# A change to a kernel

A Trainium2 kernel in raw Bass. Each change is traced through the code before it is run; then its result is given, and at the end why.

## The inputs

From the reference program:

~~~python
kernel_name = 'mk_macaron_d1_jaxref_r8_90a7e0'
_drawn_inputs = setup_inputs
def setup_inputs(seed: int=0):
    np.random.seed(seed)
    _w = jnp.asarray
    def _L0_attn_setup():
        import jax, jax.numpy as jnp
        import numpy as np
        N_HEAD = 16
        EPS = 1e-05
        ROPE_BASE = 10000.0
        key = jax.random.key(seed)
        ks = jax.random.split(key, 6)
        B, T, C = (2, 256, 128)
        s = 0.02
        return {'x': jax.random.normal(ks[0], (B, T, C), dtype=jnp.float32), 'wq': jax.random.normal(ks[1], (C, C), dtype=jnp.float32) * s, 'wk': jax.random.normal(ks[2], (C, C), dtype=jnp.float32) * s, 'wv': jax.random.normal(ks[3], (C, C), dtype=jnp.float32) * s, 'wproj': jax.random.normal(ks[4], (C, C), dtype=jnp.float32) * s, 'g_rms': jnp.ones((C // N_HEAD,), dtype=jnp.float32)}
    _L0_attn_in = _L0_attn_setup()
    def _L0_ffn_setup():
        import jax, jax.numpy as jnp
        import numpy as np
        D_MODEL, D_FF, N_EXP = (128, 512, 8)
        key = jax.random.key(seed)
        ks = jax.random.split(key, 8)
        s = lambda fan_in: 1.0 / np.sqrt(fan_in)
        x = jax.random.normal(ks[0], (4, 256, D_MODEL), dtype=jnp.float32)
        Wr = jax.random.uniform(ks[1], (N_EXP, D_MODEL), jnp.float32, -s(D_MODEL), s(D_MODEL))
        br = jax.random.uniform(ks[2], (N_EXP,), jnp.float32, -s(D_MODEL), s(D_MODEL))
        W1 = jax.random.uniform(ks[3], (N_EXP, D_FF, D_MODEL), jnp.float32, -s(D_MODEL), s(D_MODEL))
        b1 = jax.random.uniform(ks[4], (N_EXP, D_FF), jnp.float32, -s(D_MODEL), s(D_MODEL))
        W2 = jax.random.uniform(ks[5], (N_EXP, D_MODEL, D_FF), jnp.float32, -s(D_FF), s(D_FF))
        b2 = jax.random.uniform(ks[6], (N_EXP, D_MODEL), jnp.float32, -s(D_FF), s(D_FF))
        return {'x': x, 'Wr': Wr, 'br': br, 'W1': W1, 'b1': b1, 'W2': W2, 'b2': b2}
    _L0_ffn_in = _L0_ffn_setup()
    _d = {'L0_attn_x': _L0_attn_in['x'], 'L0_attn_wq': _L0_attn_in['wq'], 'L0_attn_wk': _L0_attn_in['wk'], 'L0_attn_wv': _L0_attn_in['wv'], 'L0_attn_wproj': _L0_attn_in['wproj'], 'L0_attn_g_rms': _L0_attn_in['g_rms'], 'L0_ffn_Wr': _L0_ffn_in['Wr'], 'L0_ffn_br': _L0_ffn_in['br'], 'L0_ffn_W1': _L0_ffn_in['W1'], 'L0_ffn_b1': _L0_ffn_in['b1'], 'L0_ffn_W2': _L0_ffn_in['W2'], 'L0_ffn_b2': _L0_ffn_in['b2']}
    _x0 = _d['L0_attn_x']
    _d['L0_attn_x'] = jax.random.normal(jax.random.fold_in(jax.random.key(seed), 1), (16, 256, 128), dtype=_x0.dtype)
    del _x0
    return _d
def setup_inputs(seed=0):
    import zlib
    import numpy as np
    out = dict(_drawn_inputs(seed))
    spreads = {'L0_attn_g_rms': (1.0, 0.6)}
    factors = {'L0_attn_wq': 6.196, 'L0_attn_wk': 8.0, 'L0_attn_wv': 5.443, 'L0_attn_wproj': 5.307}
    for name, (base, spread) in spreads.items():
        noise = np.random.default_rng([zlib.crc32(name.encode()), seed]).standard_normal(out[name].shape)
        drawn = base * np.exp(spread * noise) if base else spread * noise
        out[name] = jnp.asarray(drawn.astype(out[name].dtype))
    for name, factor in factors.items():
        out[name] = (out[name] * factor).astype(out[name].dtype)
    return out
~~~

## The kernel

This version passes the check below. Parts that the changes do not touch are left out, as marked.

~~~python
import concourse.bass as bass
from concourse import mybir
from contextlib import ExitStack
import numpy as np
P = 128
SEQ_TILES = 2
N_SEQ = 16
N_TILES = N_SEQ * SEQ_TILES
T = SEQ_TILES * P
N_HEAD = 16
HD = P // N_HEAD
N_EXP = 8
# ... lines 13 to 15 left out
S_TILES = N_TILES + N_EXP - 1
N_PAIR = N_TILES // 2
CH = 4
N_CHUNK = N_TILES // CH
GH = 4
N_GRP = N_HEAD // GH
R_XS = 15
# ... lines 23 to 26 left out
SPLIT = 3 * HD
R_QK = 8
R_V = 5
MAX_LEAD = 6
# ... lines 31 to 54 left out
N_LOT = 1 + N_CHUNK
ROW = P + 3
ROW_STEP = P + 16
# ... lines 58 to 85 left out
def program(nc, x, wqkvT, wpT, g_rms, wrT, br, w1T, b1, w2T, b2,
# ... lines 87 to 90 left out
    rows = nc.dram_tensor("rows", [N_TILES * P, ROW_STEP], F32).ap()
    slots = nc.dram_tensor("slots", [N_EXP * CAP + P, ROW], F32).ap()
# ... lines 93 to 96 left out
    row_tiles = rows.rearrange("(j p) d -> p j d", p=P)
    ctx = ExitStack()
    with ctx:
        def sb(name, shape, dt=F32):
            return ctx.enter_context(nc.sbuf_tensor(name, shape, dt))
# ... lines 102 to 108 left out
        Sent = sb("Sent", [P, ROW])
# ... lines 110 to 121 left out
        I = sb("I", [P, P])
        Before = sb("Before", [P, P])
        Ahead = sb("Ahead", [P, P], BF16)
        Ones = sb("Ones", [P, P], BF16)
        Ranks32 = sb("Ranks32", [P, 2, S_TILES], BF16)
        Fresh = sb("Fresh", [P, N_EXP, N_TILES], BF16)
        Rank = sb("Rank", [P, N_EXP])
        Start = sb("Start", [P, S_TILES])
        Region = sb("Region", [P, N_EXP])
        G8 = sb("G8", [P, HD])
        Cos = sb("Cos", [P, SEQ_TILES, HD])
        Sin = sb("Sin", [P, SEQ_TILES, HD])
        RopeA = sb("RopeA", [P, SEQ_TILES, 2, HD])
        RopeB = sb("RopeB", [P, SEQ_TILES, 2, HD])
        St = sb("St", [P, N_TILES, 6])
        Mean = sb("Mean", [P, N_TILES])
        Dm = sb("Dm", [P, N_TILES])
        Var = sb("Var", [P, N_TILES])
        LnVar = sb("LnVar", [P, N_TILES])
        Std = sb("Std", [P, N_TILES])
        XnT = sb("XnT", [P, 2, T])
        Lg = sb("Lg", [P, N_TILES, N_EXP])
        HotE = sb("HotE", [P, N_EXP, N_TILES])
        SeenE = sb("SeenE", [P, N_EXP, N_TILES], BF16)
        Hot, Seen = (e_major[:].rearrange("p e j -> p j e") for e_major in (HotE, SeenE))
        Mx = sb("Mx", [P, N_TILES])
        OneCol = sb("OneCol", [P, N_TILES])
        Base = sb("Base", [P, N_EXP])
        Pad = sb("Pad", [P, N_EXP])
        PadI = sb("PadI", [P, N_EXP], I32)
        End = sb("End", [P, N_EXP])
        Pads = sb("Pads", [P, 3, N_EXP])
        PadsI = sb("PadsI", [P, 3, N_EXP], I32)
        Ends = sb("Ends", [P, 3, N_EXP])
        Jump = sb("Jump", [P, 2, N_EXP])
        Limit = sb("Limit", [P, N_EXP])
        Bases = sb("Bases", [P, 3, N_EXP])
        SlotF = sb("SlotF", [P, N_TILES])
        SlotI = sb("SlotI", [P, N_TILES], I32)
        ExpC = sb("ExpC", [P, S_TILES, N_EXP])
        ExpF = sb("ExpF", [P, S_TILES])
        ExpI = sb("ExpI", [P, S_TILES], I32)
        Exp2I = sb("Exp2I", [P, S_TILES], I32)
        OffF = sb("OffF", [P, S_TILES])
        OffI = sb("OffI", [P, S_TILES], I32)
        Counts = sb("Counts", [P, N_EXP])
        SentI = sb("SentI", [P, N_EXP], I32)
        Gap = sb("Gap", [P, N_EXP])
        Done = sb("Done", [P, N_EXP + 1])
        Run = sb("Run", [P, len(ROUTE_LOTS), N_EXP], BF16)
        Place = sb("Place", [P, N_TILES, N_EXP])
        Mod = sb("Mod", [P, N_TILES], I32)
        Div = sb("Div", [P, N_TILES], I32)
        ModF = sb("ModF", [P, N_TILES], BF16)
        DivF = sb("DivF", [P, N_TILES], BF16)
        Col = sb("Col", [P, P, 2], BF16)
        Tile = sb("Tile", [P, S_TILES, 2], BF16)
        FromEnd = sb("FromEnd", [P, N_TILES], BF16)
        Row = sb("Row", [P, 1])
        AtCol = sb("AtCol", [P, N_PAIR, P, 2], BF16)
        AtTile = sb("AtTile", [P, N_PAIR, S_TILES, 2], BF16)
        ExpC2 = AtTile[:].rearrange("p b t i -> p (b t i)")[:, 0:S_TILES * 3 * N_EXP].rearrange("p (t x) -> p t x", x=3 * N_EXP)
        Ids = sb("Ids", [P, N_PAIR, 2, S_TILES, 2], BF16)
        TokF = sb("TokF", [P, S_TILES])
# ... lines 186 to 194 stand in the diff
        Bs = sb("Bs", [P, 2, FC])
        HsT = sb("HsT", [P, 2, FC, P])
        Ys = sb("Ys", [P, R_YS, P])
        QkRaw = sb("QkRaw", [P, 2, SEQ_TILES, 2 * P + N_EXP])
        Vg = sb("Vg", [P, R_V, SEQ_TILES, N_GRP, GH * 32 + HD + 1])
        Sq = sb("Sq", [P, 2, 2, SEQ_TILES, P])
        LgT = Sq[:].rearrange("p u q t d -> p u (q t d)")
        Ss = sb("Ss", [P, 2, SEQ_TILES * 2 * N_HEAD])
        Rr = sb("Rr", [P, 2, SEQ_TILES * 2 * N_HEAD])
        Rot = sb("Rot", [P, 2, 2, SEQ_TILES, P])
        RotB = sb("RotB", [P, 2, SEQ_TILES, P])
        Rn = sb("Rn", [P, 2, SEQ_TILES * 2 * N_HEAD, HD])
        Zero = sb("Zero", [P, HD])
        HL = sb("HL", [P, 2, 2, SEQ_TILES, N_HEAD, 4, HD], F32R)
        QkT = sb("QkT", [P, R_QK, 2, T], F32R)
        Smax = sb("Smax", [P, 2, SEQ_TILES, P])
        NmaxT = sb("NmaxT", [P, 2, T], F32R)
        YuT = sb("YuT", [P, N_GRP, T])
        B2row = YuT[0:1].rearrange("p g t -> p (g t)")
        Rden = sb("Rden", [P, SEQ_TILES * N_HEAD // 2, 2])
        Yn = sb("Yn", [P, SEQ_TILES, P])
        Far, After = Yn[:, 0, :].rearrange("p (j e) -> p j e", e=N_EXP), Yn[:, 1, 0:P // 2].bitcast(BF16)
        YnT = sb("YnT", [P, T])
        NotBefore = YnT[:, 0:P]
        PS = pb("PS", [P, 8, 512])
        x_in = [sem(f"x_in{c}") for c in range(N_CHUNK)]
        turn_in = sem("turn_in")
        route_in = sem("route_in")
        b1_in = sem("b1_in")
        w1_in = sem("w1_in")
        w2_in = sem("w2_in")
        b2_in = sem("b2_in")
        rope_in = sem("rope_in")
        lgT_ps = sem("lgT_ps")
        lgT_ready = sem("lgT_ready")
        wp_in = sem("wp_in")
        step_done = sem("step_done")
        stats_done = sem("stats_done")
        tables_ready = sem("tables_ready")
        ln_var = sem("ln_var")
        ln_log = sem("ln_log")
        ln_rstd = sem("ln_rstd")
        ln_shift = sem("ln_shift")
        wr_sum = sem("wr_sum")
        unit_ready = sem("unit_ready")
        wr_centred = sem("wr_centred")
        wpT_ps = sem("wpT_ps")
        wpT_ready = sem("wpT_ready")
        wpr_ps = sem("wpr_ps")
        wpr_ready = sem("wpr_ready")
        std_ready = sem("std_ready")
        logit_in = sem("logit_in")
        xr_ready = sem("xr_ready")
        x2_in = [sem(f"x2_in{u}") for u in range(R_X2)]
        sent_out = sem("sent_out")
        sent_ready = sem("sent_ready")
        lot_out = [sem(f"lot_out{i}") for i in range(len(ROUTE_LOTS))]
        lot_ready = sem("lot_ready")
        lg_terms = sem("lg_terms")
        lg_ready = sem("lg_ready")
        offs_ready = sem("offs_ready")
# ... lines 256 to 272 left out
        xs_in = [sem(f"xs_in{u}") for u in range(R_XS)]
        ws_ready = sem("ws_ready")
        xsT_ps = sem("xsT_ps")
        xsT_ready = sem("xsT_ready")
        bs_ready = sem("bs_ready")
        xb_ready = sem("xb_ready")
        h_ps = sem("h_ps")
        hA_ready = sem("hA_ready")
        hB_ready = sem("hB_ready")
        y_ps = sem("y_ps")
        y_ready = sem("y_ready")
        copied = sem("copied")
        y_kept = [sem(f"y_kept{u}") for u in range(R_YS)]
        y_out = [sem(f"y_out{u}") for u in range(R_YS)]
        mid_in = [None] + [sem(f"mid_in{i}") for i in range(1, N_LOT + 1)]
        lot_stats = sem("lot_stats")
        lot_terms = sem("lot_terms")
        xn_seq = sem("xn_seq")
        filled6 = sem("filled6")
        emptied6 = sem("emptied6")
        filled7 = sem("filled7")
        emptied7 = sem("emptied7")
        qkT_ps = sem("qkT_ps")
        qkT_ready = sem("qkT_ready")
        ss_sum = sem("ss_sum")
        ss_ready = sem("ss_ready")
        ln_ready = sem("ln_ready")
        rr_ready = sem("rr_ready")
        rot_terms = sem("rot_terms")
        rot_ready = sem("rot_ready")
        rn_ready = sem("rn_ready")
        hi_ready = sem("hi_ready")
        hl_ready = sem("hl_ready")
        max_in = [sem(f"max_in{u}") for u in range(R_QK)]
        smax_ps = sem("smax_ps")
        smax_ready = sem("smax_ready")
        score_ps = sem("score_ps")
        exp_ready = sem("exp_ready")
        rden_ready = sem("rden_ready")
        const_done = sem("const_done")
        block = ctx.enter_context(nc.Block())
        N_ALL = N_SEQ * N_GRP
        N_CONST = 20
        END = N_ALL + 5
        LOT = [None, slice(0, 2), slice(2, CH)] + [slice(CH * c, CH * c + CH) for c in range(1, N_CHUNK)]
        LN = [slice(0, N_TILES)] + LOT[1:] + [slice(a, b) for a, b in ROUTE_LOTS]
        STATS_AT = {(-3, 1)[c - 2] if c < 4 else 8 * c - 26: c + 2 for c in range(2, N_CHUNK)}
        ROOT_AT = {(-2, 2)[c - 2]: c + 2 for c in range(2, 4)}
        ROOT_BETWEEN = {8 * c - 22: c + 2 for c in range(4, N_CHUNK)}
        POOL_LOTS = 6
        GATHER_AT = {}
        for j in range(GROUPS[1], N_TILES):
            GATHER_AT.setdefault(GATHER_STEP[j - GROUPS[1]], []).append(j)
        def lot(j):
            return 1 if j < 2 else 2 + j // CH if j >= CH else 2
        B2_BANKS = 0, 1
        TURN_BANKS, LGT_BANKS, LG_BANKS = (0, 1, 4), (2, 3), (6, 5)
        COL_TILES = N_TILES // 4
        HIGH, LOW = ((0, slice(0, 3, 2)), (1, slice(0, 2))), ((0, 1), (1, 2))
        def group(m):
            return 0 <= m < N_ALL
# ... lines 334 to 341 stand in the diff
        where, used = {}, {6: 0, 7: 0}
        def use(bank, *key):
            used[bank] += 1
            where[key] = bank, used[bank]
        def late(n):
            return 0 <= n and group(n + QKT_LEAD)
        for n in range(FIRST, END):
            swap = late(n) and n % 2 == 0
            if group(n - 1) and n % 2 == 0:
                use(6, "yu", n // 2 - 1)
            for what, lead in (("yb", -5), ("nmaxT", 2), ("proj", -8)):
                if seq(n, lead) >= 0:
                    use(6 if swap else 7, what, seq(n, lead))
            if seq(n, -7) >= 0 or seq(n, 17) >= 0:
                use(7, "turn", n)
            if group(n + QKT_LEAD) and n < 0:
                use(7, "qkT", n + QKT_LEAD)
            for what, lead in (("qkv0", 16), ("qkv1", 14)):
                if seq(n, lead) >= 0:
                    use(7 if swap else 6, what, seq(n, lead))
            if n in RANK_AT:
                use(6, "rank", RANK_AT[n])
        use(7, "rank", len(ROUTE_LOTS) - 1)
        def bank_of(*key):
            return where[key][0]
        def filled(*key):
            return FILLED[where[key][0]], where[key][1]
        def emptied(*key):
            return EMPTIED[where[key][0]], where[key][1]
        def free(*key):
            return EMPTIED[where[key][0]], where[key][1] - 1
        def qkT_bank(m):
            return 7 if m < QKT_LEAD else max_bank(m - 1, 0)
        def qkT_turned(m):
            return filled("qkT", m) if m < QKT_LEAD else (qkT_ps, m - QKT_LEAD + 1)
        def qkT_copied(m):
            return emptied("qkT", m) if m < QKT_LEAD else (qkT_ready, m - QKT_LEAD + 1)
        def norm_seq(n, ahead=0):
            b = [b for b in range(N_SEQ) if n == N_GRP * b - (11 if b < 3 else 10) - ahead]
            return b[0] if b else -1
        def rank_bank(i):
            return bank_of("rank", i)
        def xt_bank(n):
            return n % 2 if n < SINGLE else 0
        def y_bank(n):
            return 6 + n % 2 if n < SINGLE else 1
        def tile_expert(k, t):
            return (Exp2I if k and t >= FULL else ExpI)[0:1, t:t + 1]
        def h_bank(n):
            return 4 if tail(n) else 2 + 2 * (n % 2)
        def relus(n):
            return n - min(max(n - TAIL_TILE, 0), S_TILES - TAIL_TILE)
        def tail(n):
            return TAIL_TILE <= n < S_TILES
        def count(first, n, u):
            return len([t for t in range(first, n + 1) if t % R_YS == u])
        @block.sync
        def _(sp):
            for dst, src in ((I, ident), (Wr, wrT)):
                sp.dma_start(dst[:], src).then_inc(turn_in, 16)
            for c in range(N_CHUNK):
# ... lines 403 to 413 left out
            for c in range(N_CHUNK):
# ... lines 415 to 419 left out
            def maxima_rows(b):
                sp.wait_ge(*emptied("nmaxT", b))
                for g in range(N_GRP):
                    sp.dma_start(QkT[SPLIT:P:32, (N_GRP * b + g) % R_QK, 0, :].bitcast(F32),
                                 NmaxT[g:P:32, b % 2, :].bitcast(F32)).then_inc(max_in[(N_GRP * b + g) % R_QK], 16)
            def late_loads():
# ... lines 426 to 429 left out
                for g in range(N_GRP):
                    for h in range(GH):
                        at = 2 * GH * HD * (g // 2) + 2 * HD * h + HD * (g % 2)
                        sp.dma_start(Wp[at:at + HD, 0:P], wpT[HD * (GH * g + h):HD * (GH * g + h + 1), :]).then_inc(wp_in, 16)
                sp.dma_start(slots[N_EXP * CAP:N_EXP * CAP + P, :], Sent[:]).then_inc(sent_out, 16)
            for s in range(S_TILES):
                sp.wait_ge(y_ready, s + 1)
# ... lines 437 to 474 left out
        def _(pool):
            nc.gpsimd.iota(Col[:], [[1, P], [0, 2]], channel_multiplier=0, allow_small_or_imprecise_dtypes=True).then_inc(const_done, 1)
            nc.gpsimd.iota(Tile[:], [[1, S_TILES], [0, 2]], channel_multiplier=0, allow_small_or_imprecise_dtypes=True).then_inc(const_done, 1)
            nc.gpsimd.memset(XX[:, :, ROW:ROW_STEP], 0.0).then_inc(const_done, 1)
# ... lines 479 to 488 left out
            nc.gpsimd.memset(Vg[:].rearrange("p u t k c -> p (u t k) c")[:, :, 0:GH * 32]
# ... lines 490 to 505 left out
            def gather(t):
                u = t % R_XS
                if t >= R_XS:
                    pool.wait_ge(y_ready, t - R_XS + 1)
                pool.indirect_dma_start(
                    Xs[:, u, 0:P + 2], None, rows,
# ... lines 512 to 516 left out
            def place(i, j):
                if j == ROUTE_LOTS[i][0]:
                    pool.wait_ge(lot_ready, i + 1)
                pool.indirect_dma_start(
                    slots, bass.IndirectOffsetOnAxis(ap=SlotI[:, j:j + 1], axis=0),
                    XX[:, j, 0:ROW], None,
                    bounds_check=N_EXP * CAP - 1, oob_is_err=False).then_inc(lot_out[i], 16)
            def scatter(t):
                n = S_TILES + t
                pool.wait_ge(y_ready, n + 1)
# ... lines 527 to 538 left out
            def lot_layernorm(i):
# ... lines 540 to 544 left out
                else:
                    pool.wait_ge(stats_done, N_CHUNK + r.stop // SEQ_TILES)
# ... lines 547 to 557 left out
            def rope(b, tt):
# ... lines 559 to 564 left out
                heads = QkRaw[:, u, tt, 0:2 * P].rearrange("p (q h d) -> p q h d", q=2, d=HD)
                nc.gpsimd.tensor_tensor(Rot[:, u, :, tt, :].rearrange("p q (h d) -> p q h d", d=HD), heads,
# ... lines 567 to 569 left out
                for a, c in ((0, half), (half, 0)):
                    last = nc.gpsimd.tensor_tensor(swapped[:, :, :, a:a + half], heads[:, :, :, c:c + half],
# ... lines 572 to 582 left out
            def split(b):
# ... lines 584 to 586 left out
                if b >= 2:
                    pool.wait_ge(*qkT_turned(N_GRP * (b - 2) + N_GRP - 1))
# ... lines 589 to 602 left out
            def lot_logits(i):
                r = slice(*ROUTE_LOTS[i])
# ... lines 605 to 612 left out
            def step(n):
                if n in DRAIN_AT:
                    nc.gpsimd.drain()
                for k, j in enumerate(STORE_AT.get(n, ())):
                    pool.wait_ge(exp_ready, 2 * n + k)
# ... lines 618 to 633 left out
            nc.gpsimd.memset(Xs, 0.0).then_inc(const_done, 1)
            pool.wait_ge(const_done, N_CONST + 1)
            pool.wait_ge(rows_out, 16 * N_CHUNK)
# ... lines 637 to 640 left out
            for t in range(S_TILES):
                pool.wait_ge(y_ready, t + 1)
# ... lines 643 to 671 left out
        def _(pe):
# ... lines 673 to 679 left out
            def logits(r):
                pe.wait_ge(xnT_ready, CH * (r + 1))
                for i in range(CH):
                    last = nc.tensor.matmul(PS[32 * i:32 * i + 32, LGT_BANKS[r], :], Wr32[:], XT[:, CH * r + i, :],
# ... lines 684 to 690 left out
            def totals():
# ... lines 692 to 697 left out
                for at, ahead, own in ((4, first, second), (5, second, every)):
                    nc.tensor.matmul(PS[:, 3, at * N_EXP:(at + 1) * N_EXP], After, ahead, start=True, stop=False)
                    last = nc.tensor.matmul(PS[:, 3, at * N_EXP:(at + 1) * N_EXP], Ahead[:], own, start=False, stop=True)
# ... lines 701 to 720 left out
            def experts(k):
# ... lines 722 to 743 left out
                def down(t):
# ... lines 745 to 750 left out
                    if n >= SINGLE:
                        pe.wait_ge(y_ready, n)
                    elif n >= 2:
                        pe.wait_ge(y_ready, n - 1)
# ... lines 755 to 775 left out
                    if t + 1 < S_TILES:
                        x_transpose(t + 1)
                    if t >= 1:
                        down(t - 1)
                    if not k:
                        if t == WP_TURN:
                            wp_turn()
                        if t == WP_ROUTER:
                            wp_router()
                        for n in RAMP_PE.get(t, ()):
                            step(n)
            def fill_const(count):
                for _ in range(count):
                    nc.tensor.matmul(PS[:, 7, :], Col[:, :, 0], Col[:].rearrange("p c i -> p (c i)").unsqueeze(1).to_broadcast([P, 2, 2 * P]),
                                     start=True, stop=True)
            def project_qkv(b, tt):
                if tt == 0:
                    pe.wait_ge(*emptied("turn", N_GRP * b - 17))
                pe.wait_ge(*free(f"qkv{tt}", b))
                nc.tensor.matmul(PS[:, bank_of(f"qkv{tt}", b), 0:3 * P + N_EXP], XnT[:, b % 2, tt * P:(tt + 1) * P], Wqkv[:],
                                 start=True, stop=True).then_inc(filled(f"qkv{tt}", b)[0], 1)
            def qk_transpose(m):
                b, g = divmod(m, N_GRP)
                u = b % 2
                heads = slice(GH * g, GH * (g + 1))
                if g == 0:
                    pe.wait_ge(hl_ready, b + 1)
                if m >= QKT_LEAD:
                    pe.wait_ge(smax_ready, 2 * (m - 1) + 1)
                else:
                    pe.wait_ge(*free("qkT", m))
                for qk in range(2):
                    for tt in range(SEQ_TILES):
                        v = HL[:, u, qk, tt, heads].bitcast(F32).rearrange("p h s d -> p (h s d)")
                        last = nc.tensor.transpose(PS[:, qkT_bank(m), qk * T + tt * P:qk * T + (tt + 1) * P], v, I[:])
                last.then_inc(qkT_turned(m)[0], 1)
            def max_scores(m, pair):
                if pair == 0:
                    pe.wait_ge(*qkT_copied(m))
                if pair == 0 and m:
                    pe.wait_ge(smax_ready, 2 * m)
                if pair == 0 and m == 0:
                    pe.wait_ge(hA_ready, TAIL_TILE)
                    pe.wait_ge(hB_ready, relus(TAIL_TILE))
                if pair == 1 and group(m - MAX_LEAD):
                    pe.wait_ge(exp_ready, 2 * (m - MAX_LEAD) + 1)
                elif pair == 1:
                    pe.wait_ge(smax_ready, 2 * m + 1)
                for tt in range(SEQ_TILES):
                    for h in (2 * pair, 2 * pair + 1):
                        rows = slice(32 * h, 32 * h + SPLIT)
                        last = nc.tensor.matmul(PS[:, max_bank(m, pair) + h % 2, tt * T:(tt + 1) * T],
                                                QkT[rows, m % R_QK, 0, tt * P:(tt + 1) * P],
                                                QkT[rows, m % R_QK, 1, :], start=True, stop=True)
                last.then_inc(smax_ps, 1)
            def max_transpose(b):
                pe.wait_ge(smax_ready, 2 * N_GRP * (b + 1))
                for tt in range(SEQ_TILES):
                    last = nc.tensor.transpose(PS[:, bank_of("nmaxT", b), tt * P:(tt + 1) * P], Smax[:, b % 2, tt, :], I[:])
                last.then_inc(filled("nmaxT", b)[0], 1)
            def scores(m):
                b, g = divmod(m, N_GRP)
# ... lines 838 to 852 stand in the diff
                        pe.wait_ge(exp_ready, 2 * m + 2)
                if m % 2 == 0:
                    pe.wait_ge(*free("yu", m // 2))
                weights = Vg[:, b % R_V].rearrange("p t k c -> p t (k c)")
# ... lines 857 to 863 stand in the diff
            def y_transpose(b):
                pe.wait_ge(*emptied("yu", 2 * b + 1))
                for tt in range(SEQ_TILES):
                    for p in range(2):
                        at = (2 * tt + p) * P
                        last = nc.tensor.transpose(PS[:, bank_of("yb", b), at:at + P], YuT[:, (2 * b + p) % N_GRP, tt * P:(tt + 1) * P], I[:])
                last.then_inc(filled("yb", b)[0], 1)
            def turn(n):
                b, c = seq(n, -7), seq(n, 17)
                if c == 0:
                    pe.wait_ge(wpr_ready, 1)
                if b >= 0:
                    pe.wait_ge(*emptied("yb", b))
                    for tt in range(SEQ_TILES):
                        last = nc.tensor.transpose(PS[:, 7, tt * P:(tt + 1) * P], Yn[:, tt, :], I[:])
                if c >= 0:
                    pe.wait_ge(xn_seq, c + 1)
                    for tt in range(SEQ_TILES):
                        last = nc.tensor.transpose(PS[:, 7, T + tt * P:T + (tt + 1) * P], XN[:, SEQ_TILES * (c % 2) + tt, :], I[:])
                last.then_inc(filled7, 1)
            def project(b):
                pe.wait_ge(*emptied("turn", N_GRP * b + 7))
                for tt in range(SEQ_TILES):
                    last = nc.tensor.matmul(PS[:, bank_of("proj", b), tt * (P + N_EXP):(tt + 1) * (P + N_EXP)], YnT[:, tt * P:(tt + 1) * P], Wp[:],
                                            start=True, stop=True)
                last.then_inc(filled("proj", b)[0], 1)
            def wp_turn():
                pe.wait_ge(wp_in, 16 * N_HEAD)
                pe.wait_ge(y_ready, SINGLE)
                nc.tensor.transpose(PS[:, 7, 0:P], Wp[:, 0:P], I[:]).then_inc(wpT_ps, 1)
            def wp_router():
                pe.wait_ge(rope_in, 16 * 5)
                pe.wait_ge(wr_centred, 2)
                pe.wait_ge(wpT_ready, 1)
                nc.tensor.matmul(PS[:, 7, P:P + N_EXP], WpT[:], WrC, start=True, stop=True).then_inc(wpr_ps, 1)
            def small(n):
                for key in (("yb", seq(n, -5)), ("nmaxT", seq(n, 2)), ("proj", seq(n, -8)), ("turn", n)):
                    if key in where:
                        pe.wait_ge(*free(*key))
                        break
                if seq(n, -5) >= 0:
                    y_transpose(seq(n, -5))
                if seq(n, 2) >= 0:
                    max_transpose(seq(n, 2))
                if seq(n, -8) >= 0:
                    project(seq(n, -8))
                if ("turn", n) in where:
                    turn(n)
            def step(n):
                if group(n):
                    scores(n)
                if n in RANK_AT:
                    rank(RANK_AT[n])
                if n == 0:
                    pe.wait_ge(y_ready, S_TILES)
                if group(n + MAX_LEAD) and n >= 0:
                    max_scores(n + MAX_LEAD, 0)
                if n < 0 or not group(n + QKT_LEAD):
                    small(n)
                if group(n - 1):
                    values(n - 1)
                if group(n + QKT_LEAD) and n < 0:
                    qk_transpose(n + QKT_LEAD)
                if group(n + MAX_LEAD):
                    max_scores(n + MAX_LEAD, 1)
                if group(n + QKT_LEAD) and n >= 0:
# ... lines 930 to 969 left out
        def _(act):
# ... lines 971 to 980 left out
            def chunk_copy(c):
                act.wait_ge(xnT_ps, c + 1)
                copy(XT[:, c, :], PS[:, TURN_BANKS[c % len(TURN_BANKS)], :]).then_inc(xnT_ready, 1)
            def logits_copy(r):
                act.wait_ge(lgT_ps, r + 1)
                copy(LgT[:, r, :], PS[:, LGT_BANKS[r], :]).then_inc(lgT_ready, 1)
            def ids():
                act.wait_ge(at_tile, 1)
                act.wait_ge(const_done, N_CONST)
                nc.scalar.activation(Ids[:, :, 1, :, :], AtTile[:], ACT.Copy, scale=Row[:, 0:1]).then_inc(ids_ready, 1)
            def experts(k):
                K0 = k * S_TILES
                def x_evacuate(t):
                    n = K0 + t
                    act.wait_ge(xsT_ps, n + 1)
                    if n >= 2:
                        act.wait_ge(h_ps, n - 1)
                    copy(XsT[:, n % 2, :], PS[:, xt_bank(n), 0:P]).then_inc(xsT_ready, 1)
                def relu(t):
                    n = K0 + t
                    act.wait_ge(h_ps, n + 1)
                    act.wait_ge(bs_ready, n + 1)
                    if n >= 2:
                        act.wait_ge(y_ps, n - 1)
                    for c in range(FC if tail(n) else 2):
                        last = nc.scalar.activation(HsT[:, n % 2, c, :], PS[:, h_bank(n) + c // 2, (c % 2) * P:(c % 2 + 1) * P],
                                                    ACT.Relu, bias=Bs[:, n % 2, c:c + 1])
                    last.then_inc(hA_ready, 1)
                def w_copy(t):
                    n = K0 + t
                    e = act.value_load(tile_expert(k, t), min_val=0, max_val=N_EXP - 1)
                    if n >= R_WS:
                        act.wait_ge(h_ps, n - R_WS + 1)
                    copy(Ws[:, n % R_WS, :], W1[:, ds(e * D_FF, D_FF)]).then_inc(ws_ready, 1)
                def begin():
                    act.wait_ge(slots_ready, k + 1)
                    act.wait_ge(w1_in, 16 * 2)
                    for t in range(R_WS):
                        w_copy(t)
                def run():
                    x_evacuate(0)
                    for t in range(S_TILES):
                        if k:
                            for n in DRAIN_FIRST.get(t, ()):
                                step(n)
                            if t == LAST["inverse"]:
                                inverse_deviation(N_LOT + len(ROUTE_LOTS))
                        relu(t)
                        if t + 1 < S_TILES:
                            x_evacuate(t + 1)
                        if t + R_WS < S_TILES:
                            if k and t + R_WS == FULL:
                                act.wait_ge(slots_ready, 3)
                            w_copy(t + R_WS)
                        if k:
                            for n in DRAIN_SECOND.get(t, ()):
                                step(n)
                        else:
                            if t == WP_TURN:
                                act.wait_ge(wpT_ps, 1)
                                copy(WpT[:], PS[:, 7, 0:P]).then_inc(wpT_ready, 1)
                            if t in INVERSE_TILE:
                                inverse_deviation(INVERSE_TILE[t])
                            for n in RAMP_ACT.get(t, ()):
                                step(n)
# ... lines 1046 to 1058 stand in the diff
                act.wait_ge(*filled("yu", j))
                if b >= 2:
                    act.wait_ge(*filled("yb", b - 2))
                copy(YuT[:, j % N_GRP, :], PS[:, 6, 0:T]).then_inc(emptied6, 1)
# ... lines 1063 to 1069 stand in the diff
                act.wait_ge(*filled("turn", n))
                if b >= 0:
                    last = copy(YnT[:], PS[:, 7, 0:T])
                if c >= 0:
                    if c >= 2:
                        act.wait_ge(*filled("qkv1", c - 2))
                    last = copy(XnT[:, c % 2, 0:T], PS[:, 7, T:2 * T])
                last.then_inc(emptied7, 1)
            def qkv_square(b, tt):
                act.wait_ge(*filled(f"qkv{tt}", b))
                if b >= 2:
                    act.wait_ge(ss_ready, b - 1)
                qk = PS[:, bank_of(f"qkv{tt}", b), 0:2 * P].rearrange("p (q d) -> p q d", q=2)
                nc.scalar.activation(Sq[:, b % 2, :, tt, :], qk, ACT.Square)
            def qkv_copy(b, tt):
                if b >= 2:
                    act.wait_ge(rot_ready, 2 * (b - 2) + 2)
                if b >= R_V:
                    act.wait_ge(*filled("yu", 2 * (b - R_V) + 1))
                copy(QkRaw[:, b % 2, tt, :], PS[:, bank_of(f"qkv{tt}", b), 0:2 * P + N_EXP])
                copy(Vg[:, b % R_V, tt, :, 0:GH * 32].rearrange("p k (h r) -> p k h r", r=32)[:, :, :, 0:HD],
                     PS[:, bank_of(f"qkv{tt}", b), 2 * P + N_EXP:3 * P + N_EXP].rearrange("p (k h d) -> p k h d", k=N_GRP, d=HD)).then_inc(emptied(f"qkv{tt}", b)[0], 1)
# ... lines 1092 to 1098 stand in the diff
                act.wait_ge(ss_ready, b + 1)
                if b >= 2:
                    act.wait_ge(rn_ready, b - 1)
                nc.scalar.activation(Rr[:, u], Ss[:, u], ACT.Ln).then_inc(ln_ready, 1)
                act.wait_ge(ln_ready, b + 1)
                nc.scalar.activation(Rr[:, u], Rr[:, u], ACT.Exp, scale=-0.5).then_inc(rr_ready, 1)
            def first_copy(n):
                if seq(n, 16) >= 0:
                    qkv_square(seq(n, 16), 0)
                    qkv_copy(seq(n, 16), 0)
            def second_square(n):
                if seq(n, 14) >= 0:
                    qkv_square(seq(n, 14), 1)
            def second_copy(n):
                if seq(n, 14) >= 0:
                    qkv_copy(seq(n, 14), 1)
            def small_copy(n):
                if seq(n, 2) >= 0:
                    max_copy(seq(n, 2))
                if ("turn", n) in where:
                    turn_copy(n)
            def high(b):
                u, n = b % 2, SEQ_TILES * N_HEAD
                act.wait_ge(rn_ready, b + 1)
                for qk, slots in HIGH:
                    hl = HL[:, u, qk].rearrange("p t h s d -> p (t h) s d")
                    last = copy(hl[:, :, slots, :], Rn[:, u, n * qk:n * qk + n].unsqueeze(2).to_broadcast([P, n, 2, HD]))
                last.then_inc(hi_ready, 1)
            def step(n):
                if group(n):
                    exps(n, 0)
                if late(n - 1):
                    second_copy(n - 1)
                if not late(n):
                    small_copy(n)
                if n in ROOT_BETWEEN:
                    inverse_deviation(ROOT_BETWEEN[n])
                if group(n):
                    exps(n, 1)
                if group(n - 1) and n % 2 == 0:
                    yu_copy(n // 2 - 1)
                if group(n + QKT_LEAD):
                    qkT_copy(n + QKT_LEAD)
                if late(n):
                    first_copy(n)
                    second_square(n)
                    small_copy(n)
                if n in ROOT_AT:
                    inverse_deviation(ROOT_AT[n])
                if norm_seq(n, 1) >= 0:
                    inverse_root(norm_seq(n, 1))
                if not late(n):
                    first_copy(n)
                    second_square(n)
                    second_copy(n)
                if n in INVERSE_AT:
                    inverse_deviation(N_LOT + 1 + INVERSE_AT[n])
            nc.scalar.preload_act_table_set("natural_log_exp_and_others")
            for c in range(6):
                chunk_copy(c)
            logits_copy(0)
            for c in range(6, N_CHUNK):
# ... lines 1161 to 1180 left out
        def _(dve):
# ... lines 1182 to 1191 left out
            def moments(i):
# ... lines 1193 to 1195 left out
                else:
                    dve.wait_ge(stats_done, N_CHUNK + (r.stop // SEQ_TILES if i else 0))
# ... lines 1198 to 1210 left out
            def row_shift(i):
                r = slice(*ROUTE_LOTS[i - 1]) if i else slice(0, N_TILES)
# ... lines 1213 to 1273 left out
            def lot_logits(i):
                r = slice(*ROUTE_LOTS[i])
# ... lines 1276 to 1278 left out
            def lot_seen(i):
                a, b = ROUTE_LOTS[i]
                link(seen(slice(a, b)))
# ... lines 1282 to 1295 left out
            def lot_place(i):
                dve.wait_ge(*emptied("rank", i))
                slot_numbers(slice(*ROUTE_LOTS[i])).then_inc(lot_ready, 1)
# ... lines 1299 to 1324 left out
            def route():
                every = slice(0, N_TILES)
                for r in range(2):
                    half = slice(r * N_TILES // 2, (r + 1) * N_TILES // 2)
# ... lines 1329 to 1370 left out
                for b in (slice(c, c + COL_TILES // 2) for c in range(0, N_PAIR, COL_TILES // 2)):
# ... lines 1372 to 1386 left out
            def experts(k):
                K0 = k * S_TILES
                def scale(t):
                    n = K0 + t
                    u, ring, sems, xs = (t % R_X2, R_X2, x2_in, Xs2) if k else (t % R_XS, R_XS, xs_in, Xs)
# ... lines 1392 to 1396 left out
                def load(t):
# ... lines 1398 to 1403 left out
                    xs = Xs2[:, t % R_X2, 0:P] if k else Xs[:, t % R_XS, 0:P]
# ... lines 1405 to 1415 left out
                def output(t):
# ... lines 1417 to 1424 left out
                    xs = Xs2[:, t % R_X2, 0:P] if k else Xs[:, t % R_XS, 0:P]
                    nc.vector.scalar_tensor_tensor(out=Ys[:, n % R_YS, :], in0=PS[:, y_bank(n), 0:P], scalar=0.5, in1=xs,
                                                   op0=ALU.mult, op1=ALU.add).then_inc(y_ready, 1)
# ... lines 1428 to 1478 left out
            def xn(b):
                dve.wait_ge(ln_rstd, lot(SEQ_TILES * b) + 1)
                if b >= 2:
                    dve.wait_ge(*filled("turn", N_GRP * (b - 2) - 17))
# ... lines 1483 to 1511 left out
            def maxima(m, pair):
                b, g = divmod(m, N_GRP)
                dve.wait_ge(smax_ps, 2 * m + pair + 1)
                if b >= 2:
                    dve.wait_ge(*filled("nmaxT", b - 2))
                at = 64 * pair + g
                nc.vector.tensor_reduce(Smax[:, b % 2, :, at:at + 33:32].rearrange("p t h -> p h t"),
                                        PS[:, max_bank(m, pair):max_bank(m, pair) + 2, :].rearrange("p h (t s) -> p h t s", s=T),
                                        AX, ALU.max).then_inc(smax_ready, 1)
            def y_normalise(b):
# ... lines 1522 to 1525 left out
                if b >= 1:
                    dve.wait_ge(*filled("turn", N_GRP * (b - 1) + 7))
# ... lines 1528 to 1538 left out
            def residual_stats(b):
                dve.wait_ge(*emptied("proj", b))
                stats(slice(SEQ_TILES * b, SEQ_TILES * b + SEQ_TILES), stats_done)
# ... lines 1542 to 1548 left out
            def step(n):
                if n in RANK_AT:
                    lot_take(RANK_AT[n])
                if group(n + MAX_LEAD) and n >= 0:
                    maxima(n + MAX_LEAD, 0)
# ... lines 1554 to 1557 left out
                if group(n + MAX_LEAD):
                    maxima(n + MAX_LEAD, 1)
# ... lines 1560 to 1580 left out
                if n in HOT_AT:
                    if HOT_AT[n] < len(POOL_LOGITS_AT):
                        dve.wait_ge(lg_ready, HOT_AT[n] + 1)
                    one_hot(slice(*ROUTE_LOTS[HOT_AT[n]]))
                if n in PICK_AT:
                    pick(slice(*ROUTE_LOTS[PICK_AT[n]]))
# ... lines 1587 to 1590 left out
            def last_lot(t):
                i = len(ROUTE_LOTS) - 1
                r = slice(*ROUTE_LOTS[i])
# ... lines 1594 to 1617 left out
            for c in range(N_CHUNK):
                dve.wait_ge(x_in[c], 16)
                stats(slice(CH * c, CH * c + CH), stats_done)
# ... lines 1621 to 1629 left out
def kernel(**inputs):
# ... lines 1631 to 1636 left out
    freqs = np.outer(np.arange(T, dtype=np.float32), inv_freq).astype(np.float32)
# ... lines 1638 to 1641 left out
    row = np.arange(P)
    arrays = {
        "x": lay(a["x"].reshape(N_TILES * P, P)),
        "wqkvT": lay(np.concatenate([a["wq"].T, a["wk"].T, a["wv"].T], 1)),
        "wpT": lay(a["wproj"].T),
        "g_rms": lay(a["g_rms"]),
        "wrT": lay(a["Wr"].T),
# ... lines 1649 to 1666 left out
    return r.results[0]["out"].reshape(N_SEQ, T, P)
~~~

## The check

Each version is built for the chip and then run in the instruction-level simulator with its race detector on. The run must end, and the outputs must be finite and agree with the reference within bounds. A version can fail by a data race, a semaphore race, a deadlock, NaN or inf, wrong values, a read of memory that it has not written, or a refusal by the build. The simulator fills memory that was never written with NaN and refuses most reads of bytes that still belong to an earlier tile. The race detector takes semaphore waits and drains, with what follows from them, as order. Queue order serves between TensorE's matmuls and transposes, except in the row-tile case below; on another engine it does not order a compute instruction's write after an earlier compute instruction's read, whatever the distance. It also counts as data races, when nothing orders them, two engines on one PSUM bank and 32-partition quadrant, reads included; two matmuls from different row tiles of one tiling mode into one bank and quadrant; and two Pool instructions in which different Q7 cores both read or both write the same 16 partitions, the cores being counted from each operand's start partition. A wait on an engine's compute instruction covers its earlier compute instructions. Most reads of SBUF or PSUM bytes last written under another tensor's name are refused, padding included.

## Change 1, to the kernel above

~~~diff
--- before.py
+++ after.py
@@ -186,9 +186,9 @@
         TokI = sb("TokI", [P, S_TILES], I32)
         Xs2 = AtCol[:].rearrange("p b d i -> p (b d i)").bitcast(F32)[:, 0:R_X2 * ROW].rearrange("p (u r) -> p u r", r=ROW)
         Xr = sb("Xr", [P, 2, P])
-        Pt = sb("Pt", [P, 2, GH, SEQ_TILES, T])
-        Xs = Pt[:].rearrange("p u h c t -> p (u h c t)")[:, 0:R_XS * ROW].rearrange("p (u x) -> p u x", x=ROW)
-        XT = Pt[:].rearrange("p u h c t -> p (u h c t)").rearrange("p (c x) -> p c x", c=N_CHUNK)
+        Pt = sb("Pt", [P, 2, SEQ_TILES, 2, GH // 2, T])
+        Xs = Pt[:].rearrange("p u c a b t -> p (u c a b t)")[:, 0:R_XS * ROW].rearrange("p (u x) -> p u x", x=ROW)
+        XT = Pt[:].rearrange("p u c a b t -> p (u c a b t)").rearrange("p (c x) -> p c x", c=N_CHUNK)
         XsT = sb("XsT", [P, 2, P])
         Ws = sb("Ws", [P, R_WS, D_FF])
         W1 = sb("W1", [P, N_EXP * D_FF])
@@ -334,8 +334,8 @@
         def seq(n, lead):
             b, r = divmod(n + lead, N_GRP)
             return b if r == 0 and 0 <= b < N_SEQ else -1
-        def score_bank(m, pair):
-            return 4 if pair else 0 if m % 2 and group(m + MAX_LEAD) else 2
+        def score_bank(m, c):
+            return 4 if c else 0 if m % 2 else 2
         def max_bank(m, pair):
             return 2 if m < MAX_LEAD else 2 * ((m + pair) % 2)
         FILLED, EMPTIED = {6: filled6, 7: filled7}, {6: emptied6, 7: emptied7}
@@ -838,15 +838,17 @@
                 pe.wait_ge(max_in[m % R_QK], 16 * (m // R_QK + 1))
                 pe.wait_ge(smax_ready, min(2 * (m + MAX_LEAD - 1) + (1 if m else 2), 2 * N_ALL))
                 if m:
-                    pe.wait_ge(exp_ready, 2 * m)
+                    pe.wait_ge(exp_ready, 2 * m - 2)
                     pe.wait_ge(qkT_ready, min(m, N_ALL - QKT_LEAD))
                 for c in range(SEQ_TILES):
+                    if m and c:
+                        pe.wait_ge(exp_ready, 2 * m)
                     for h in range(GH):
                         rows = slice(32 * h, 32 * h + SPLIT + 1)
-                        last = nc.tensor.matmul(PS[:, score_bank(m, h // 2) + h % 2, c * T:(c + 1) * T],
+                        last = nc.tensor.matmul(PS[:, score_bank(m, c) + h % 2, h // 2 * T:(h // 2 + 1) * T],
                                                 QkT[rows, m % R_QK, 1, c * P:(c + 1) * P],
                                                 QkT[rows, m % R_QK, 0, :], start=True, stop=True)
-                last.then_inc(score_ps, 1)
+                    last.then_inc(score_ps, 1)
             def values(m):
                 b, g = divmod(m, N_GRP)
                 if m == N_ALL - 1:
@@ -857,7 +859,7 @@
                 for c in range(SEQ_TILES):
                     for h in range(GH):
                         at = (GH * 32 + HD + 1) * g + 32 * h - (HD + 1) * (g % 2)
-                        last = nc.tensor.matmul(PS[32 * h:32 * h + 32, 6, 0:T], weights[:, c, at:at + 32], Pt[:, m % 2, h, c, :],
+                        last = nc.tensor.matmul(PS[32 * h:32 * h + 32, 6, 0:T], weights[:, c, at:at + 32], Pt[:, m % 2, c, h % 2, h // 2, :],
                                                 start=(m % 2 == 0 and c == 0), stop=(m % 2 == 1 and c == SEQ_TILES - 1))
                 if m % 2 == 1:
                     last.then_inc(filled6, 1)
@@ -1046,13 +1048,12 @@
                             if t in HIGH_TILE:
                                 high(HIGH_TILE[t])
                 return begin, run
-            def exps(m, pair):
-                if pair == 0:
-                    act.wait_ge(score_ps, m + 1)
-                    if m == 0:
-                        act.wait_ge(y_ready, S_TILES)
-                nc.scalar.activation(Pt[:, m % 2, 2 * pair:2 * pair + 2, :, :].rearrange("p h c t -> p (h c t)"),
-                                     PS[:, score_bank(m, pair):score_bank(m, pair) + 2, :].rearrange("p h t -> p (h t)"),
+            def exps(m, c):
+                act.wait_ge(score_ps, 2 * m + c + 1)
+                if m == 0 and c == 0:
+                    act.wait_ge(y_ready, S_TILES)
+                nc.scalar.activation(Pt[:, m % 2, c].rearrange("p a b t -> p (a b t)"),
+                                     PS[:, score_bank(m, c):score_bank(m, c) + 2, :].rearrange("p h t -> p (h t)"),
                                      ACT.Exp, bias=1.0).then_inc(exp_ready, 1)
             def yu_copy(j):
                 b = j // 2
@@ -1063,7 +1064,7 @@
             def max_copy(b):
                 act.wait_ge(*filled("nmaxT", b))
                 if b >= 2:
-                    act.wait_ge(score_ps, N_GRP * (b - 1))
+                    act.wait_ge(score_ps, 2 * N_GRP * (b - 1))
                 nc.scalar.activation(NmaxT[:, b % 2, :], PS[:, bank_of("nmaxT", b), 0:T], ACT.Copy, bias=-1.0, scale=-1.0).then_inc(emptied("nmaxT", b)[0], 1)
             def turn_copy(n):
                 b, c = seq(n, -7), seq(n, 17)
@@ -1092,7 +1093,7 @@
             def qkT_copy(m):
                 act.wait_ge(*qkT_turned(m))
                 if m >= R_QK:
-                    act.wait_ge(score_ps, m - R_QK + 1)
+                    act.wait_ge(score_ps, 2 * (m - R_QK + 1))
                 copy(QkT[:, m % R_QK].rearrange("p q t -> p (q t)"), PS[:, qkT_bank(m), :]).then_inc(qkT_copied(m)[0], 1)
             def inverse_root(b):
                 u = b % 2
~~~

### Trace

1. The hunks in order:
 - `Pt` becomes `[P, 2, SEQ_TILES, 2, GH // 2, T]`; the views `Xs` and `XT` are re-flattened.
 - `score_bank(m, c)` gives 4 for c=1, otherwise 0 for odd m and 2 for even m. The `group(m + MAX_LEAD)` condition goes.
 - `scores`: the first `exp_ready` wait drops to 2m-2, and a wait for 2m is added before c=1. The output goes to bank `score_bank(m, c) + h % 2`, columns `h // 2 * T`. `score_ps` rises twice per group.
 - `values` reads `Pt[:, m % 2, c, h % 2, h // 2, :]`.
 - `exps(m, c)` waits for `score_ps` 2m+c+1 and handles one c for all four heads.
 - `max_copy` and `qkT_copy` double their `score_ps` counts.

2. Size and aliases. Old `Pt` has 2·4·2·256 = 4096 floats per partition, and new has 2·2·2·2·256 = 4096. `Xs` takes 15·131 = 1965 of them and `XT` takes 8·512. Both views flatten everything, so their bytes do not move. Closed.

3. Layout from score to value. For m=1, c=0, h=3 the score goes to bank 0+1, columns 256:512. The ACT read `PS[:, 0:2, :]` flattens as (h%2, h//2, t). The output `Pt[:, 1, 0]` flattens as (a, b, t), so h=3 lands at a=1, b=1. `values` reads `c, h % 2, h // 2` = 0, 1, 1, which matches. For h=2, bank +0 and columns 256:512 give a=0, b=1, which also matches. The read covers two banks, 1024 fp32, as before. Values are right.

4. Semaphore counts. `scores(m)` raises `score_ps` to 2m+1 and then 2m+2. `exps(0,0)` waits for 1, `exps(0,1)` for 2, and `exps(63,1)` for 128, the final count. `qkT_copy(8)` waits for 2·1, so `scores(0)` is complete. `max_copy(2)` waits for 8, so groups 0 to 3 are complete. Old counts map exactly.

5. Does the c=0 bank still have a reader when `scores(m)` starts? At m=10 the bank is 2, and the last exponential there was `exps(8,0)`, the 17th increment. The wait is 18, so that closes. `max_scores(14, 1)` at step 8 also used bank 2; the wait `smax_ready` 2·15+1 = 31 covers its maxima. The bank of `qk_transpose` is guarded by `qkT_ready`, whose count m is kept; the value of QKT_LEAD is not printed. At m=59 bank 0 is new: its last maxima, `max_bank(63, 1)` = 0, need 128, and the wait is min(129, 128) = 128. Closed.

6. `max_scores(n + 6, 1)` overwrites the bank of `exps(n, 0)`. At n=10, m=16, pair 1 is in bank 2 and waits for `exp_ready` 21, which is `exps(10,0)`, the exact reader of banks 2 and 3. Bank 4 for c=1 is protected by the added wait 2m, meaning `exps(m-1,1)` is complete. Closed.

7. `Pt` order. `exps(m, 0)` overwrites what `values(m - 2)` read. PE issues `values(m-2)` in step m-1, before `scores(m)`, and the count 2m+1 is raised by the latter; the check lets such a wait cover earlier instructions. `values(m)` follows `scores(m+1)`, whose c=1 wait is 2m+2, and `values(63)` has its own wait for 128. Both are ordered.

8. Could the waits form a cycle? `scores(m)` c=1 needs `exps(m-1,1)`, which needs only `scores(m-1)` and earlier ACT work. ACT issues it before the `qkT_copy` that `scores(m)` already awaited. No new edge points forward. At m=0 the added wait is skipped and `y_ready` is still awaited before the first `Pt` write. No cycle follows.

9. Which row tiles write which bank within one c? Operands start at `rows = slice(32 * h, 32 * h + SPLIT + 1)`, with SPLIT = 24: partitions 0:25, 32:57, 64:89, 96:121. These are four 32-row tiles. The stationary slice has 128 columns, so every output covers all four PSUM quadrants.
 - Old at m=0: h=0 to bank 2, h=1 to bank 3, h=2 to bank 4, h=3 to bank 5. Each row tile had its own bank.
 - New at m=0, c=0: h=0 to bank 2 columns 0:256, h=1 to bank 3 columns 0:256, h=2 to bank 2 columns 256:512, h=3 to bank 3 columns 256:512.

 Row tiles 0 and 64 share bank 2, and row tiles 32 and 96 share bank 3.

10. Does anything order h=0 before h=2? The only waits are before the c loop and, for m>0, at `if m and c`, which stands outside the h loop. `last.then_inc(score_ps, 1)` comes after all four heads, and PE waits on nothing between them. Disjoint columns do not help: the Trainium skill's PSUM page says different row tiles may not access one bank at the same time, and that two such writes of one tiling mode into one bank and quadrant raise the collision error. Its TensorE page says matmuls in different row groups run concurrently. The check itself withholds queue order across row tiles.

11. Could `max_scores` show the same sharing closed by something? There the two heads of a pair go to bank +0 and +1. Where both pairs use bank 2 (m < 6), pair 1 first waits for `smax_ready` 2m+1. Row tiles are separated by bank or semaphore there, and the new `scores` loop has neither.

12. The layout, counts, bank reuse against ACT and DVE, and `Pt` reuse all hold, so neither wrong values through indexing nor a hang is expected. The sharing in step 9 occurs in the very first `scores(0)` and in every later group, on any schedule. The forecast is a PSUM bank race between TensorE matmuls of heads 0 and 2, and likewise 1 and 3.

Verdict before the run: it fails with a data race (chance of passing: 4 in 100).

### Result

The version failed with a data race.

~~~text
PsumBankConflict: PSUM bank conflict (core 0): PE WRITE(PS) and the earlier PE WRITE(PS) both use PSUM bank 2, partitions 0-31, and nothing orders them: the earlier instruction is PE instruction #615 and engine PE is only synchronized with PE instructions through #610. PSUM collision: two Tensor Engine matmuls from different row tiles (stationary operands at SBUF partitions 0 and 64, tiling mode 32x128) write the same PSUM bank quadrant (partitions 0-127 and 0-127) without ordering. The PE array runs different row tiles of one tiling mode concurrently; on trn2 this is NRT error 1004 (PSUM_COLLISION) at 4 or more fp32 columns per matmul and silently wrong sums at 1-2 columns.
Prior Instruction I-4435 :  PE Matmult wait:S[smax_ready]>=12 out=[dt.float32@PS_set+1024:[[4096, 128], [1, 256]]] in=[dt.float32r@QkT_set:[[4096, 25], [1, 256]], dt.float32r@QkT_set+256:[[4096, 25], [1, 128]]] start_tensor_calc=True stop_tensor_calc=True tile_size=(32, 128) tile_position=(0, 0) 
Current Instruction I-4437 :  PE Matmult out=[dt.float32@PS_set+1280:[[4096, 128], [1, 256]]] in=[dt.float32r@QkT_set+262144:[[4096, 25], [1, 256]], dt.float32r@QkT_set+262400:[[4096, 25], [1, 128]]] start_tensor_calc=True stop_tensor_calc=True tile_size=(32, 128) tile_position=(64, 0) 
~~~

## Trying a fix

Step 9 found it: I-4435 is head 0 (tile position 0) and I-4437 head 2 (position 64), both in bank 2, columns 0:256 and 256:512, in scores(0). A TensorE wait before head 2 must cover heads 0 and 1, for either c.

~~~diff
--- before.py
+++ after.py
@@ -845,9 +845,12 @@
                         pe.wait_ge(exp_ready, 2 * m)
                     for h in range(GH):
+                        if h == 2:
+                            pe.wait_ge(score_ps, 4 * m + 2 * c + 1)
                         rows = slice(32 * h, 32 * h + SPLIT + 1)
                         last = nc.tensor.matmul(PS[:, score_bank(m, c) + h % 2, h // 2 * T:(h // 2 + 1) * T],
                                                 QkT[rows, m % R_QK, 1, c * P:(c + 1) * P],
                                                 QkT[rows, m % R_QK, 0, :], start=True, stop=True)
-                    last.then_inc(score_ps, 1)
+                        if h % 2:
+                            last.then_inc(score_ps, 1)
             def values(m):
                 b, g = divmod(m, N_GRP)
@@ -1050,5 +1053,5 @@
                 return begin, run
             def exps(m, c):
-                act.wait_ge(score_ps, 2 * m + c + 1)
+                act.wait_ge(score_ps, 4 * m + 2 * c + 2)
                 if m == 0 and c == 0:
                     act.wait_ge(y_ready, S_TILES)
@@ -1065,5 +1068,5 @@
                 act.wait_ge(*filled("nmaxT", b))
                 if b >= 2:
-                    act.wait_ge(score_ps, 2 * N_GRP * (b - 1))
+                    act.wait_ge(score_ps, 4 * N_GRP * (b - 1))
                 nc.scalar.activation(NmaxT[:, b % 2, :], PS[:, bank_of("nmaxT", b), 0:T], ACT.Copy, bias=-1.0, scale=-1.0).then_inc(emptied("nmaxT", b)[0], 1)
             def turn_copy(n):
@@ -1094,5 +1097,5 @@
                 act.wait_ge(*qkT_turned(m))
                 if m >= R_QK:
-                    act.wait_ge(score_ps, 2 * (m - R_QK + 1))
+                    act.wait_ge(score_ps, 4 * (m - R_QK + 1))
                 copy(QkT[:, m % R_QK].rearrange("p q t -> p (q t)"), PS[:, qkT_bank(m), :]).then_inc(qkT_copied(m)[0], 1)
             def inverse_root(b):
~~~

Head 1's increment gives 4m+2c+1 and covers head 0, so heads 2 and 3 enter banks whose earlier row tiles have finished. Head 3 gives 4m+2c+2, the count for exps; the other two waits become four per group, ending at 256. The self-wait needs only earlier TensorE work, so no cycle appears. Remaining risks are a left-out reader of score_ps, the order of increments from different row tiles, and bank 0's new late use. Chance of passing: 85 in 100.

The patched version passed the check.

The run confirms that the wait before head 2, with the doubled counts, satisfies the whole check; no hunk was tested alone, and the patched version was not run on a chip. It cures the fault, keeps the split by `c`, and gives up overlap between heads 0, 1 and heads 2, 3. Head 2 needs head 0 and head 3 needs head 1; the single wait before head 2 serves both. The waits of `max_copy` and `qkT_copy` end at 224; 256 is the wait of `exps(63, 1)`.

## Why change 1 failed

The deciding rule is on the Trainium skill's PSUM page: different row tiles of one tiling mode may not write one PSUM bank and quadrant unordered. Before the change, `score_bank(m, h // 2) + h % 2` gave each of the four row tiles a bank of its own, so no order among them was needed. The page reports error 1004 at four or more fp32 columns; these matmuls have 256, so a chip run would be harmed (not run).

The trace in hindsight. The forecast was right, by the true cause. Step 9 decided it by assigning row tiles to banks at m=0, and step 10 by finding no wait within the `h` loop.

Step 8 is false in part: "ACT issues it before the `qkT_copy` that `scores(m)` already awaited". That holds only for m up to `N_ALL - QKT_LEAD`; after that the `min` freezes the count, and the awaited copy precedes `exps(m-1,1)`. The absence of a cycle still stands, because `exps(m-1,1)` needs only `scores(m-1)` and earlier ACT work.

Step 5 noted that QKT_LEAD is not printed. The failing run stopped at the row-tile conflict. The patched version keeps the change's `exp_ready`, `qkT_ready` and `smax_ready` counts and its late use of bank 0, and it passed with them.

To carry over. When a change regroups TensorE matmuls that take operands from different row tiles, list row tile against PSUM bank for each stretch without a wait. Disjoint columns of one bank and quadrant do not separate different row tiles.
